# A change to a kernel

A Trainium2 kernel in raw Bass. Each change is traced through the code before it is run; then its result is given, and at the end why.

## The inputs

From the reference program:

~~~python
kernel_name = 'mk_prb_d1_jaxref_r4_b799e8'
~~~

The reference program's inputs, by name, type and shape:

~~~text
L0_attn_x: float32 [16, 1024, 256]
L0_attn_Wq: float32 [256, 256]
L0_attn_bq: float32 [256]
L0_attn_Wk: float32 [256, 256]
L0_attn_bk: float32 [256]
L0_attn_Wv: float32 [256, 256]
L0_attn_bv: float32 [256]
L0_attn_Wo: float32 [256, 256]
L0_attn_bo: float32 [256]
L0_attn_token_positions: int32 [512]
L0_ffn_W_fc: float32 [1024, 256]
L0_ffn_W_proj: float32 [256, 1024]
~~~

## The kernel

This version passes the check below. Parts that the changes do not touch are left out, as marked.

~~~python
from contextlib import ExitStack
import numpy as np
import concourse.bass as bass
from concourse import mybir
F32, F32R, BF16, I32 = mybir.dt.float32, mybir.dt.float32r, mybir.dt.bfloat16, mybir.dt.int32
ALU, ACT, AX = mybir.AluOpType, mybir.ActivationFunctionType, mybir.AxisListType
P = 128
B, S, D = 16, 1024, 256
H, DK, F = 16, 16, 1024
NF = DK // 2
THETA, LN_EPS, SCALE = 10000.0, 1e-5, 1.0 / DK ** 0.5
BETA, THRESHOLD, STEPS = 0.9, 1.0, 5
NT = S // P
G = 512
NG = S // G
KD = D // P
NFT = F // P
NTILE = H // 2
NQUAD = H // 4
VW = DK + 1
# ... lines 21 to 27 left out
NU = len(UNITS)
NUNIT = NQUAD * NU
NSLOT = 2
NSTEP = NUNIT // 2
NFC = NG * NFT
# ... lines 33 to 50 left out
RUN_AT = {n + h * NSTEP // 2: [(u + 2 * NU * h, seg) for u, seg in run] for h in range(2) for n, run in RUNS.items()}
WEIGHED = [x for n in sorted(RUN_AT) for x in RUN_AT[n]]
NSEG = len(WEIGHED)
assert len(set(WEIGHED)) == NSEG == NQUAD * sum(map(len, UNITS))
LAST_RUN = RUN_AT.pop(NSTEP)
# ... lines 56 to 59 left out
GROUP_END = {}
# ... lines 61 to 64 left out
NUMER_AT = {n: end for n, run in RUN_AT.items() for end in GROUP_END if WEIGHED[GROUP_END[end] - 1] == run[-1]}
NUMER_AT[0] = (NQUAD - 1, NG - 1)
# ... lines 67 to 93 left out
for table, count in ((MLP_AT, 2 * (NFC - 1)), (MLP_FINAL, 2 * (NFT + 1))):
# ... lines 95 to 99 left out
RELU_AT = {**expanded_at(MLP_AT, NFC), (7, 0): (0,), (7, 3): (1,)}
RELU_FINAL = {at: tuple(i + NFT for i in x) for at, x in expanded_at(MLP_FINAL, NFT).items()}
for table, items in ((RELU_AT, range(NFC)), (RELU_FINAL, range(NFT, NFC))):
# ... lines 103 to 119 left out
def spike_thresholds():
    f = np.float32
# ... lines 122 to 125 left out
            mem = f(f(f(BETA) * mem + y) - reset * f(THRESHOLD))
            spikes += bool(mem - f(THRESHOLD) > 0)
        return spikes
    edges = []
    for n in range(1, STEPS + 1):
        lo, hi = f(0), f(2)
        while np.nextafter(lo, hi) < hi:
            mid = f((lo + hi) / f(2))
            mid = mid if lo < mid < hi else np.nextafter(lo, hi)
# ... lines 135 to 141 stand in the diff
        def here():
            return (nc.sbuf_base + 31) // 32 * 32
        def sb(name, shape, dt=F32):
            return ctx.enter_context(nc.sbuf_tensor(name, shape, dt))
        def over(name, shape, dt, at):
# ... lines 147 to 153 stand in the diff
        h_at = [rot_at + 4 * KB * n for n in (0, 2, 1, 3)]
        h_sq = [over(f"h_sq{i}", [P, G], F32, at) for i, at in enumerate(h_at)]
        h_hi = [over(f"h_hi{i}", [P, G], F32R, at + 2 * KB) for i, at in enumerate(h_at)]
        h_lo = [over(f"h_lo{i}", [P, G], F32R, at) for i, at in enumerate(h_at)]
        y_sb = sb("y_sb", [P, 2, G])
        xn_at = here()
        xn = sb("xn", [P, NT, D])
        squares = over("squares", [P, 4, 2, G], BF16, xn_at)
        count = sb("count", [P, G], BF16)
        q_ring = sb("q_ring", [P, 2, 2, S], F32R)
        k_ring = sb("k_ring", [P, 2, 2, S], F32R)
        wqk_hi, wqk_lo = sb("wqk_hi", [P, KD, 4 * P], F32R), sb("wqk_lo", [P, KD, 4 * P], F32R)
        wv_hi, wv_lo = sb("wv_hi", [P, KD, D], F32R), sb("wv_lo", [P, KD, D], F32R)
        wfc_hi, wfc_lo = sb("wfc_hi", [P, KD, F], F32R), sb("wfc_lo", [P, KD, F], F32R)
        wproj_hi, wproj_lo = sb("wproj_hi", [P, NFT, D], F32R), sb("wproj_lo", [P, NFT, D], F32R)
        wo_sb = sb("wo_sb", [P, KD, D])
        table = sb("table", [P, 2, S])
        xT_hi, xT_lo = sb("xT_hi", [P, KD, S], F32R), sb("xT_lo", [P, KD, S], F32R)
        v_sb = sb("v_sb", [P, NT, H, VW])
        attn_at = here()
        attn = sb("attn", [P, KD, S])
        numer_at = here()
        numer = [sb(f"numer{i}", [P, S]) for i in range(2)]
        denom = sb("denom", [64, P])
        recip_at = here()
        recip_rows = sb("recip_rows", [P, S])
        rs = [sb(f"rs{i}", [P, 2, D]) for i in range(2)]
        fin = [sb(f"fin{i}", [P, 2, D]) for i in range(2)]
        fin += [over(f"fin{i}", [P, 2, D], F32, recip_at + 2 * KB * (i - 2)) for i in range(2, 4)]
        shift = sb("shift", [NG * H, G], F32R)
        row_max = sb("row_max", [P, NT, NG * H])
        wqk_in, wv_in, wfc_in, wproj_in = (
            over(n, shape, F32, at) for n, shape, at in (
                ("wqk_in", [P, KD, 4 * P], numer_at), ("wv_in", [P, KD, D], recip_at),
                ("wfc_in", [P, KD, F], attn_at), ("wproj_in", [P, NFT, D], probs_at)))
        sel_in = over("sel_in", [P, 5 * H], F32, probs_at + 8 * KB)
        bv_rep = over("bv_rep", [P, KD, P], F32, probs_at + 16 * KB)
        const = sb("const", [P, 2 * P])
        ident, causal = const[:, 0:P], const[:, P:2 * P]
        sel = sb("sel", [P, 5 * H], BF16)
        by_one = [sel[:, (1 - g) * H:(3 - g) * H] for g in range(NG)]
        by_one_twice = sel[:, 3 * H:5 * H]
        bqk_sb, neg_bqk = sb("bqk_sb", [P, 4]), sb("neg_bqk", [P, 4])
        bv_sb, bo_sb = sb("bv_sb", [P, KD]), sb("bo_sb", [P, D])
        stats = sb("stats", [P, NT, 6])
        mean, var, mean_gap, rstd = (sb(n, [P, NT]) for n in ("mean", "var", "mean_gap", "rstd"))
        ln_a, ln_b, neg_half = (sb(n, [P, NT]) for n in ("ln_a", "ln_b", "neg_half"))
        bound_max = sb("bound_max", [P, 1])
        q_max, k_max, k_max1, k_low, gap, gap_all = (
            sb(n, [NG * H, 1]) for n in ("q_max", "k_max", "k_max1", "k_low", "gap", "gap_all"))
        flag = sb("flag", [1, 1], I32)
        recip_dram = nc.dram_tensor("recip_dram", [KD, H // KD, S], F32, kind="Internal").ap()
        qk_dram = nc.dram_tensor("qk_dram", [B, 2, 2, 2, P, S], F32, kind="Internal").ap()
        shift_dram = nc.dram_tensor("shift_dram", [B, 2, NTILE, S], F32, kind="Internal").ap()
        acc_dram = nc.dram_tensor("acc_dram", [B, S, D], F32, kind="Internal").ap()
        pair = [ctx.enter_context(nc.psum_tensor(f"pair{i}", [P, 2, G], F32)) for i in range(4)]
        pv_bank = pair[2][:, 0, :]
        proj_bank, fc_bank = pair[2][:, 1, :], (pair[3][:, 0, :], pair[3][:, 1, :])
        v_bank = (fc_bank[0], fc_bank[1], fc_bank[0], fc_bank[1])
# ... lines 213 to 218 stand in the diff
        first_xT_bank = halves[0] + halves[1]
        first_qk_bank = (fc_bank, halves[0], halves[1], fc_bank)
        first_fc_bank = halves[0]
        first_norm_bank, bias_bank = pair[1][:, 0, :], pair[1][:, 1, 0:D]
        first_rot = rot + [over(f"first_rot{i}", [P, 2, G], F32, probs_at + (24 + 8 * i) * KB) for i in range(2)]
        first_rot_b = rot_b + [over(f"first_rot_b{i}", [P, 2, G], F32, probs_at + (28 + 8 * i) * KB) for i in range(2)]
        def sem(name):
            return ctx.enter_context(nc.semaphore(name))
        w_in = [sem(f"w_in_{n}") for n in ("qk", "v", "fc", "proj")]
        w_hi, w_lo = ([sem(f"w_{part}_{n}") for n in ("qk", "v", "fc", "proj")] for part in ("hi", "lo"))
        warm = sem("warm")
        consts_in, table_in, bias_in, wo_in = sem("consts_in"), sem("table_in"), sem("bias_in"), sem("wo_in")
        cleared, consts_done = sem("cleared"), sem("consts_done")
        bias_rep, bias_ps, bias_done = sem("bias_rep"), sem("bias_ps"), sem("bias_done")
        x_in, x_half = sem("x_in"), sem("x_half")
        sqrt_done, root_step = sem("sqrt_done"), sem("root_step")
        stats_done, var_done = sem("stats_done"), sem("var_done")
        ln_step, vec_step = sem("ln_step"), sem("vec_step")
        rstd_done, xn_done = sem("rstd_done"), sem("xn_done")
        xT_ps, xT_hi_done, xT_lo_done = sem("xT_ps"), sem("xT_hi_done"), sem("xT_lo_done")
        qk_ps, rot_even, rot_done, rot_sum = sem("qk_ps"), sem("rot_even"), sem("rot_done"), sem("rot_sum")
        plane_hi, plane_lo, sq_done = sem("plane_hi"), sem("plane_lo"), sem("sq_done")
        planes_out = [sem("planes_out0"), sem("planes_out1")]
        ring_in = [sem("ring_in0"), sem("ring_in1")]
        v_ps, v_copied = sem("v_ps"), sem("v_copied")
        v_turn, qk_turn, fc_turn, proj_turn = sem("v_turn"), sem("qk_turn"), sem("fc_turn"), sem("proj_turn")
        wo_ps, out_done = sem("wo_ps"), sem("out_done")
        fin_in = [sem(f"fin_in{n}") for n in range(4)]
        out_sent = [sem(f"out_sent{n}") for n in range(4)]
        norm_ps, bound_step, shift_used, gap_done, gap_max, flag_done = (
            sem(n) for n in ("norm_ps", "bound_step", "shift_used", "gap_done", "gap_max", "flag_done"))
        gap_clear, low_done, round_done = sem("gap_clear"), sem("low_done"), sem("round_done")
        shift_out = sem("shift_out")
        max_ps, max_done, max_step = sem("max_ps"), sem("max_done"), sem("max_step")
        exact_done, exact_out = sem("exact_done"), sem("exact_out")
        exact_ring = [sem("exact_ring0"), sem("exact_ring1")]
        fc_ps, relu_done, sq_h, h_hi_done, h_lo_done, proj_done = (
            sem(n) for n in ("fc_ps", "relu_done", "sq_h", "h_hi_done", "h_lo_done", "proj_done"))
        y_copied, spike_step, acc_done = sem("y_copied"), sem("spike_step"), sem("acc_done")
        rs_in, acc_out = ([sem(f"{n}{i}") for i in range(2)] for n in ("rs_in", "acc_out"))
        rs_biased = sem("rs_biased")
# ... lines 260 to 265 stand in the diff
        NMAX = H * NT
        QMAX = NMAX // NQUAD
        RING_DMAS = 2 * 3 * 2 + 1
        stood = sem("stood")
        def alone(eng, s, value):
            eng.wait_ge(s, value)
            eng.sem_inc(stood, 1)
        block = ctx.enter_context(nc.Block())
        def items_before(b, again):
            return (b + 1) * NFC - (0 if again else NFT)
        def halves_before(b, again):
            return (b + 1) * NG - (0 if again else 1)
# ... lines 278 to 284 left out
        def _(sp):
            def rows(t, d):
                return t[d].rearrange("(t p) d -> p t d", p=P)
            sp.dma_start(xn[:, 0:4, :], rows(x, 0)[:, 0:4, :]).then_inc(x_half, 16)
            sp.dma_start(xn[:, 4:8, :], rows(x, 0)[:, 4:8, :]).then_inc(x_in, 16)
            sp.dma_start(const[:, :], consts).then_inc(consts_in, 16)
            sp.dma_start(bqk_sb[:, :], bqk).then_inc(consts_in, 16)
            sp.dma_start(sel_in[:, :], selectors).then_inc(consts_in, 16)
            for n, dst, src in ((0, wqk_in, wqk), (2, wfc_in, wfc), (3, wproj_in, wproj), (1, wv_in, wv)):
                sp.dma_start(dst[:, :, :], src.rearrange("(k p) n -> p k n", p=P)).then_inc(w_in[n], 16)
                if n == 0:
                    sp.dma_start(table[:, :, :], tables.rearrange("t p s -> p t s")).then_inc(table_in, 16)
            sp.dma_start(bv_sb[:, :], bv).then_inc(bias_in, 16)
            sp.dma_start(bo_sb[:, :], bo.partition_broadcast(P)).then_inc(bias_in, 16)
            sp.dma_start(wo_sb[:, :, :], wo.rearrange("(k p) n -> p k n", p=P)).then_inc(wo_in, 16)
            def load_x(nb, d):
                alone(sp, norm_ps, nb + 1)
                sp.dma_start(xn[:, :, :], rows(x, d)).then_inc(x_in, 16)
            def store_planes(nb, d, u, low=rot_b * 2):
# ... lines 304 to 306 left out
                for lo, src in enumerate((planes[u % 2][:, :, :].bitcast(F32), low[u][:, :, :])):
                    sp.dma_start(qk_dram[d, is_k, lo, :, :, g * G:(g + 1) * G].rearrange("e p s -> p e s"), src
                                 ).then_inc(planes_out[u % 2], 16)
# ... lines 310 to 323 left out
            def store_shift(d, landed):
                for g in range(NG):
                    sp.dma_start(shift_dram[d].rearrange("h t s -> (h t) s")[:, g * G:(g + 1) * G],
                                 shift[g * H:(g + 1) * H, :].bitcast(F32)).then_inc(landed, 16)
            def load_rs(b, d, g, used, again, half=None):
                h = g if half is None else half
                for a in range(2):
                    if used:
                        alone(sp, acc_out[a], (b * 2 + g + again) * 16)
                    sp.dma_start(rs[a][:, :, :], rows(x, d)[:, 4 * h + 2 * a:4 * h + 2 * a + 2, :]).then_inc(rs_in[a], 16)
            def store_acc(b, d, g, a, again, half=None):
                h = g if half is None else half
                alone(sp, acc_done, (b * 2 + g + again) * 2 + a + 1)
                sp.dma_start(rows(acc_dram, d)[:, 4 * h + 2 * a:4 * h + 2 * a + 2, :], rs[a][:, :, :]
                             ).then_inc(acc_out[a], 16)
            def load_back():
                for a in range(2):
                    alone(sp, acc_out[a], B * 2 * 16)
                    alone(sp, out_sent[2 + a], 16)
                    sp.dma_start(rs[a][:, :, :], rows(out, 0)[:, 4 + 2 * a:6 + 2 * a, :]).then_inc(rs_in[a], 16)
            def store_back():
                for a in range(2):
                    alone(sp, acc_done, B * 4 + a + 1)
                    sp.dma_start(rows(out, 0)[:, 4 + 2 * a:6 + 2 * a, :], rs[a][:, :, :]).then_inc(acc_out[a], 16)
            def load_fin(b, d, again):
# ... lines 349 to 351 left out
                for n in range(4):
                    sp.dma_start(fin[n][:, :, :], rows(acc_dram, d)[:, 2 * n:2 * n + 2, :]).then_inc(fin_in[n], 16)
            def store_out(b, d, n):
                alone(sp, out_done, b * 4 + n + 1)
                sp.dma_start(rows(out, d)[:, 2 * n:2 * n + 2, :], fin[n][:, :, :]).then_inc(out_sent[n], 16)
            def gather(b, quad, last):
                k, base = quad // 2, quad % 2 * 64
                if last and quad % 2 == 0:
                    alone(sp, wo_ps, b * 4)
                alone(sp, numer_done, (b * NQUAD + quad) * 2 + 2)
                sp.dma_start(denom[base // 2:base // 2 + 32, :], numer[quad % 2][DK:P:32, :]).then_inc(denom_in, 16)
                for i in range(4):
                    sp.dma_start(attn[base + DK * i:base + DK * (i + 1), k, :],
                                 numer[quad % 2][32 * i:32 * i + DK, :]).then_inc(numer_in[k], 16)
            def spread_recip(b, k, last):
                alone(sp, recip_done, b * KD + k + 1)
                sp.dma_start(recip_dram[k].rearrange("h (c q) -> (h c) q", q=P), denom[:, :]
                             ).then_inc(recip_out, 16)
# ... lines 370 to 375 left out
                sp.dma_start(recip_rows[:, :],
                             recip_dram[k].unsqueeze(1).broadcast_to([H // KD, DK, S])
                             ).then_inc(recip_in, 16)
# ... lines 379 to 387 left out
            def opening():
# ... lines 389 to 395 left out
                alone(sp, shift_out, NG * 16)
# ... lines 397 to 401 left out
            def interval(b, att, last, more, norm, final=False, again=False, x_at=None, half=None):
                nb = b + 1
                d, nd = (b - B, nb - B) if again else (b, nb)
                for n in range(NSTEP):
                    if att and n == 0:
                        load_rs(b, d, 1, True, again, half)
                    if last and n == 0:
                        gather(b - 1, 3, True)
                    if last and n == 1:
                        spread_recip(b - 1, 1, True)
                    if att and n == 1:
                        load_ring(b, d, 1, b * 2 * NUNIT if last else None)
# ... lines 414 to 417 left out
                    if last and n in (5, 6, 7, 8):
                        store_out(b - 1, d - 1, n - 5)
                    if att and n == 6:
                        load_ring(b, d, 2, b * 2 * NUNIT + 2 * NU)
                    if att and n == 8:
                        gather(b, 0, last)
# ... lines 424 to 426 left out
                        alone(sp, shift_used, nb + 1)
                        store_shift(nd, shift_out)
                    if att and n == 10:
                        gather(b, 1, last)
                        load_ring(b, d, 3, b * 2 * NUNIT + 4 * NU)
                    if att and n == 12:
                        spread_recip(b, 0, last)
                        for a in range(2):
                            store_acc(b, d, 1, a, again, half)
# ... lines 436 to 441 stand in the diff
                    if more and n == 14:
                        for s in planes_out:
                            alone(sp, s, (nb + 1) * 4 * 16)
                        alone(sp, shift_out, (nb + 1) * NG * 16)
                        if not att:
                            sp.wait_ge(cleared, 4)
                        load_ring(nb, nd, 0, b * 2 * NUNIT + 6 * NU if att else None)
# ... lines 449 to 456 stand in the diff
                load_fin(b, d, again)
                for n in range(4):
                    store_out(b, d, n)
                for n in range(4):
                    alone(sp, out_sent[n], (b + 1) * 16)
            opening()
            interval(0, True, False, True, True, half=0)
            with nc.Fori(1, B - 2, engines=bass.OrderedEngineSet([sp.engine]), hint_back_edge=True) as b:
# ... lines 465 to 476 stand in the diff
                    interval(b - 1, False, False, True, False, again=True)
                    exact(b, b - B)
                    interval(b, True, False, False, False, again=True)
                    last_output(b, b - B, True)
        @block.gpsimd
        def _(pool):
            def chained(ins):
                ins.then_inc(ln_step, 1)
            pool.memset(neg_half[:, :], -0.5).then_inc(warm, 1)
            pool.memset(ln_b[:, :], 1.0).then_inc(warm, 1)
            pool.memset(v_sb[:, :, :, DK:VW], 1.0).then_inc(cleared, 1)
# ... lines 488 to 492 left out
            def root(xb):
# ... lines 494 to 497 left out
                chained(pool.tensor_tensor(ln_b[:, :], ln_a[:, :], ln_a[:, :], ALU.mult))
                pool.wait_ge(ln_step, base + 2)
                chained(pool.tensor_tensor(ln_b[:, :], ln_b[:, :], var[:, :], ALU.mult))
                alone(pool, ln_step, base + 3)
                chained(pool.tensor_scalar(ln_b[:, :], ln_b[:, :], -0.5, 1.5, ALU.mult, ALU.add))
                pool.wait_ge(ln_step, base + 4)
                chained(pool.tensor_tensor(ln_b[:, :], ln_b[:, :], ln_a[:, :], ALU.mult))
                alone(pool, ln_step, base + 5)
                pool.tensor_copy(rstd[:, :], ln_b[:, :]).then_inc(rstd_done, 1)
            def low_fc():
                pool.wait_ge(w_hi[2], 1)
                for k in range(KD):
                    pool.tensor_tensor(wfc_lo[:, k, :], wfc_in[:, k, :], wfc_hi[:, k, :].bitcast(F32), ALU.subtract
                                       ).then_inc(w_lo[2], 1)
            def low_proj(part):
                pool.wait_ge(w_hi[3], 1)
                at = slice(2 * part, 2 * part + 2)
                pool.tensor_tensor(wproj_lo[:, at, :], wproj_in[:, at, :], wproj_hi[:, at, :].bitcast(F32), ALU.subtract
                                   ).then_inc(w_lo[3], 1)
            def add_bias(b, g, a, again):
                pool.wait_ge(rs_in[a], (b * 2 + g + again + 1) * 16)
                for t in range(2):
                    ins = pool.tensor_tensor(rs[a][:, t, :], rs[a][:, t, :], bo_sb[:, :], ALU.add)
                ins.then_inc(rs_biased, 1)
# ... lines 522 to 532 left out
            def mask(b, n):
                at = diagonals(n)
                alone(pool, exp_done, (b * NUNIT + n) * 2 + 2)
                for m in at:
                    view = probs[BUFFER[n]][:, :, m:m + P]
                    ins = pool.affine_select(view, view, [[0, 4], [1, P]], ALU.is_ge, 0.0, base=0, channel_multiplier=-1)
                ins.then_inc(mask_done, 1)
# ... lines 540 to 591 left out
        def _(act):
            def high_xT(tb, n, banks=xT_bank):
                g, k = n // 2, n % 2
                act.wait_ge(xT_ps, tb * 4 + n + 1)
                act.activation(xT_hi[:, k, g * G:(g + 1) * G], banks[n], ACT.Copy).then_inc(xT_hi_done, 1)
            def plane_qk(nb, u, part=rot * 2):
                act.wait_ge(rot_sum, nb * 4 + u + 1)
                if u >= 2:
                    act.wait_ge(planes_out[u % 2], (nb * 2 + 1) * 2 * 16)
# ... lines 601 to 606 left out
            def take_v(b, n):
                act.wait_ge(v_ps, b * 4 + n + 1)
                act.activation(v_sb[:, 2 * n:2 * n + 2, :, 0:DK], v_bank[n].rearrange(
                    "p (t h d) -> p t h d", t=2, d=DK), ACT.Copy).then_inc(v_copied, 1)
            def first_rectify(i):
# ... lines 612 to 614 left out
                elif i < 4:
                    act.wait_ge(planes_out[i // 2], 2 * 16)
# ... lines 617 to 619 left out
                act.activation(h_sq[i % HB][:, :], first_fc_bank[i % 2], ACT.Relu).then_inc(relu_done, 1)
            def rectify(nb, item, i):
# ... lines 622 to 624 left out
                elif i == 1:
                    act.wait_ge(planes_out[0], (nb * 2 + 2) * 2 * 16)
# ... lines 627 to 629 left out
                elif i == 3:
                    act.wait_ge(planes_out[1], (nb * 2 + 2) * 2 * 16)
# ... lines 632 to 634 left out
                act.activation(h_sq[i % HB][:, :], fc_bank[i % 2], ACT.Relu).then_inc(relu_done, 1)
            def weigh(b, n, pr, last):
                before = BEFORE[n]
                if pr == 0 and (last or before >= 0):
                    act.wait_ge(pv_done, (b + before // NUNIT) * NSEG + WEIGHED_BY[before % NUNIT])
                m = 2 * n + pr
                act.wait_ge(scores_ps, b * 2 * NUNIT + m + 1)
                act.activation(probs[BUFFER[n]][:, 2 * pr:2 * pr + 2, :], pair[m % NSLOT][:, :, :],
                               ACT.Exp, scale=SCALE).then_inc(exp_done, 1)
# ... lines 644 to 708 left out
        def _(dve):
# ... lines 710 to 713 left out
            def small_constants():
# ... lines 715 to 717 left out
                dve.tensor_scalar(neg_bqk[:, :], bqk_sb[:, :], -1.0, None, ALU.mult).then_inc(consts_done, 1)
# ... lines 719 to 731 left out
            def variance(xb):
                base = xb * 6
                dve.wait_ge(stats_done, xb * NT + NT)
# ... lines 735 to 738 left out
                dve.tensor_tensor(mean_gap[:, :], mean_gap[:, :], mean_gap[:, :], ALU.mult).then_inc(vec_step, 1)
                dve.tensor_scalar(mean[:, :], mean[:, :], 0.5, None, ALU.mult).then_inc(vec_step, 1)
                dve.tensor_scalar(var[:, :], var[:, :], 1.0 / D, LN_EPS, ALU.mult, ALU.add).then_inc(vec_step, 1)
# ... lines 742 to 749 left out
            def first_root():
# ... lines 751 to 753 left out
                dve.tensor_tensor(mean_gap[:, :], rstd[:, :], rstd[:, :], ALU.mult).then_inc(root_step, 1)
                dve.wait_ge(root_step, 2)
                dve.tensor_tensor(mean_gap[:, :], mean_gap[:, :], var[:, :], ALU.mult).then_inc(root_step, 1)
                dve.wait_ge(root_step, 3)
                dve.tensor_scalar(mean_gap[:, :], mean_gap[:, :], -0.5, 1.5, ALU.mult, ALU.add).then_inc(root_step, 1)
                dve.wait_ge(root_step, 4)
                dve.tensor_tensor(rstd[:, :], rstd[:, :], mean_gap[:, :], ALU.mult).then_inc(rstd_done, 1)
            def normalise(xb, t):
                dve.wait_ge(rstd_done, xb + 1)
                dve.tensor_scalar(xn[:, t, :], xn[:, t, :], mean[:, t:t + 1], rstd[:, t:t + 1],
                                  ALU.subtract, ALU.mult).then_inc(xn_done, 1)
            def low_xT(tb, n, banks=xT_bank):
                g, k = n // 2, n % 2
                cols = slice(g * G, (g + 1) * G)
# ... lines 768 to 770 left out
            def rotate(nb, u, eo, used):
# ... lines 772 to 778 left out
                if eo == 0:
# ... lines 780 to 785 left out
                    dve.scalar_tensor_tensor(part[:, 1, :], bank, bias, sin, ALU.add, ALU.mult).then_inc(rot_even, 1)
                else:
                    if u >= 2:
                        dve.wait_ge(planes_out[u % 2], (nb * 2 + 1) * 2 * 16)
                    dve.scalar_tensor_tensor(part_b[:, 0, :], bank, neg_bias, sin, ALU.subtract, ALU.mult, reverse0=True)
                    dve.scalar_tensor_tensor(part_b[:, 1, :], bank, bias, cos, ALU.add, ALU.mult).then_inc(rot_done, 1)
            def first_rotate(u, eo):
# ... lines 793 to 799 left out
                if eo == 0:
                    dve.scalar_tensor_tensor(part[:, 0, :], bank, bias, cos, ALU.add, ALU.mult)
                    dve.scalar_tensor_tensor(part[:, 1, :], bank, bias, sin, ALU.add, ALU.mult).then_inc(rot_even, 1)
                else:
                    dve.scalar_tensor_tensor(part_b[:, 0, :], bank, neg_bias, sin, ALU.subtract, ALU.mult, reverse0=True)
                    dve.scalar_tensor_tensor(part_b[:, 1, :], bank, bias, cos, ALU.add, ALU.mult).then_inc(rot_done, 1)
# ... lines 806 to 809 left out
            def invert(b, k):
                dve.wait_ge(denom_in, (b * NQUAD + 2 * k + 2) * 16)
                dve.reciprocal(denom[:, :], denom[:, :]).then_inc(recip_done, 1)
            def divide(b, k):
                dve.wait_ge(numer_in[k], (b + 1) * 2 * 4 * 16)
                dve.wait_ge(recip_in, (b * KD + k + 1) * 16)
                dve.tensor_tensor(attn[:, k, :], attn[:, k, :], recip_rows[:, :], ALU.mult).then_inc(attn_done, 1)
            def finish(b, n, banks=o_bank):
                dve.wait_ge(fin_in[n], b * 16 + 16)
                dve.wait_ge(wo_ps, b * 4 + n + 1)
                dve.tensor_tensor(fin[n][:, :, :], banks[n].rearrange("p (t d) -> p t d", d=D), fin[n][:, :, :], ALU.add
                                  ).then_inc(out_done, 1)
# ... lines 822 to 859 left out
            def activate_h(item, i):
                dve.wait_ge(relu_done, item + i + 1)
                sq, hi = h_sq[i % HB][:, :], h_hi[i % HB][:, :]
                dve.tensor_tensor(sq, sq, sq, ALU.mult).then_inc(sq_h, 1)
                dve.wait_ge(sq_h, item + i + 1)
                dve.tensor_copy(hi, sq).then_inc(h_hi_done, 1)
            def spikes(half, added, a, s, biased=None):
                base = (half * 2 + a) * STEPS
                y = y_sb[:, a, :]
                if s == 0:
                    dve.wait_ge(y_copied, half * 2 + a + 1)
# ... lines 871 to 876 left out
                else:
# ... lines 878 to 882 left out
                    dve.scalar_tensor_tensor(
                        rs[a][:, :, :], count[:, :].rearrange("p (t d) -> p t d", d=D), 1.0 / STEPS,
                        rs[a][:, :, :], ALU.mult, ALU.add).then_inc(acc_done, 1)
            def take_y(items, group):
                dve.wait_ge(proj_done, items)
                dve.tensor_copy(y_sb[:, group % 2, :], proj_bank).then_inc(y_copied, 1)
            def take_numer(b, quad, g, last):
                dve.wait_ge(pv_done, b * NSEG + GROUP_END[quad, g])
                if g == 0 and quad % 2 == 0 and (last or quad):
                    dve.wait_ge(numer_in[0 if quad else 1], (b * 2 + quad) * 4 * 16)
                    dve.wait_ge(denom_in, (b * NQUAD + quad) * 16)
                dve.tensor_copy(numer[quad % 2][:, g * G:(g + 1) * G], pv_bank).then_inc(numer_done, 1)
            def opening():
# ... lines 896 to 939 left out
                for a in range(2):
                    alone(dve, rs_biased, a + 1)
                    dve.sem_inc(acc_done, 1)
            def interval(b, att, last, more, norm, final=False, again=False):
# ... lines 944 to 947 left out
                for at in ((n, place) for n in range(NSTEP) for place in range(PLACES)):
# ... lines 949 to 957 left out
                    if att and n and place == 2 and n in NUMER_AT:
                        take_numer(b, *NUMER_AT[n], last)
                    if last and at == INVERT_LAST:
                        invert(b - 1, 1)
# ... lines 962 to 969 left out
                    if last and place == 2 and n in O_AT:
                        finish(b - 1, O_AT[n])
# ... lines 972 to 977 left out
                    if att and at == INVERT_AT:
                        invert(b, 0)
# ... lines 980 to 988 left out
                            spikes(half_of(b, 1, final, again), B * 4 + a, a, s)
                    if more and at in SPIKES_NEXT:
                        a, s = SPIKES_NEXT[at]
                        spikes(half_of(b, 0, final, again), (nb * 2 + again) * 2 + a, a, s, nb * 4 + a + 1)
                    if norm:
                        for t in STATS_AT.get(at, ()):
                            statistics(nb + 1, t)
                        if at == VAR_AT:
# ... lines 997 to 1002 stand in the diff
                divide(b, 1)
                for n in range(4):
                    finish(b, n, end_bank)
            dve.memset(q_ring[:, :, :, :].bitcast(F32), 0.0).then_inc(cleared, 1)
            opening()
            interval(0, True, False, True, True)
            with nc.Fori(1, B - 2, engines=bass.OrderedEngineSet([dve.engine]), hint_back_edge=True) as b:
# ... lines 1010 to 1016 stand in the diff
            with dve.If(loose > 0):
                with dve.Fori(B, 2 * B) as b:
                    alone(dve, round_done, b - B + 1)
                    for t in range(NT):
                        statistics(b + 1, t)
                    variance(b + 1)
                    for t in range(NT):
                        normalise(b + 1, t)
# ... lines 1025 to 1027 left out
                    last_output(b)
        @block.tensor
        def _(pe):
            def split_product(bank, parts):
                for n, (lhsT, rhs) in enumerate(parts):
                    ins = pe.matmul(bank, lhsT, rhs, start=n == 0, stop=n == len(parts) - 1)
                return ins
            def half_rows(turn):
                return slice(turn % 2 * P // 2, (turn % 2 + 1) * P // 2)
            def transpose(b, tb, n, att, again):
                g, k = n // KD, n % KD
                pe.wait_ge(xn_done, tb * NT + 4 * g + 4)
                if n == 0 and att:
                    pe.wait_ge(y_copied, halves_before(b, again) * 2)
# ... lines 1042 to 1045 left out
                for t in range(4):
                    ins = pe.transpose(xT_bank[n][:, t * P:(t + 1) * P], xn[:, 4 * g + t, k * P:(k + 1) * P], ident)
                ins.then_inc(xT_ps, 1)
# ... lines 1049 to 1066 left out
            def query_key_products(u, turn, banks):
                g, is_k = u // 2, u % 2
                cols = slice(g * G, (g + 1) * G)
                terms = [(w, x, k) for k in range(KD) for w, x in ((wqk_hi, xT_hi), (wqk_lo, xT_hi), (wqk_hi, xT_lo))]
                for n, (w, x, k) in enumerate(terms):
                    for eo in range(2):
                        rows = half_rows(eo + turn)
                        m = slice((2 * is_k + eo) * P, (2 * is_k + eo + 1) * P)
                        ins = pe.matmul(banks[eo], w[rows, k, m], x[rows, k, cols], start=turn == 0 and n == 0,
                                        stop=turn == 1 and n == len(terms) - 1, skip_group_check=True)
                        if turn and n == len(terms) - 1:
                            ins.then_inc(qk_ps, 1)
                if turn == 0:
                    ins.then_inc(qk_turn, 1)
            PART = 12
            def value_part(m, turn, n):
                a, k, term = n // 6, n // 3 % KD, n % 3
                rows, t = half_rows(m + turn), 2 * m + a
# ... lines 1085 to 1087 left out
            def expand_part(i, turn, n, banks):
                g, f, k, term = i // ITEMS_OF_GROUP, 2 * (i % ITEMS_OF_GROUP) + n // 6, n // 3 % KD, n % 3
                rows, m, a = half_rows(i + turn), slice(f * P, (f + 1) * P), n // 6
# ... lines 1091 to 1093 left out
            def contract_part(i, turn, n):
                f, a, t, term = 2 * (i % ITEMS_OF_GROUP) + n // 6, n // 6, n // 3 % 2, n % 3
                rows = half_rows(i + turn + 1)
                hi, lo = h_hi[i % HB], h_lo[i % HB]
                h, w = ((hi, wproj_hi), (hi, wproj_lo), (lo, wproj_hi))[term]
                return pe.matmul(proj_bank[:, t * D:(t + 1) * D], h[rows, a * T2 + t * P:a * T2 + (t + 1) * P], w[rows, f, :],
                                 start=i % ITEMS_OF_GROUP == 0 and turn == 0 and n == 0,
                                 stop=i % ITEMS_OF_GROUP == ITEMS_OF_GROUP - 1 and turn == 1 and n == PART - 1,
                                 skip_group_check=True)
            def await_values(b, m, turn, again):
                if turn:
                    pe.wait_ge(v_turn, b * 4 + m + 1)
                elif m < 2:
                    pe.wait_ge(relu_done, items_before(b, again) - 1 + m)
                else:
                    pe.wait_ge(v_copied, b * 4 + m - 1)
            def await_expand(nb, item, i, turn, final, opens):
# ... lines 1111 to 1113 left out
                elif i > i0 + 1:
                    pe.wait_ge(relu_done, item + i - 1)
# ... lines 1116 to 1123 left out
            def await_contract(item, i, turn, out=None, copied=None):
# ... lines 1125 to 1129 left out
                if copied is not None and i % ITEMS_OF_GROUP == 0:
                    pe.wait_ge(y_copied, copied + i // ITEMS_OF_GROUP)
# ... lines 1132 to 1184 left out
            def multiply_out(bank, b, n):
                for a in range(2):
                    t = 2 * n + a
                    ins = split_product(bank[:, a * D:(a + 1) * D],
                                        [(attn[:, k, t * P:(t + 1) * P], wo_sb[:, k, :]) for k in range(KD)])
                ins.then_inc(wo_ps, 1)
            def output(b, n):
                if n == 0:
                    pe.wait_ge(attn_done, (b + 1) * KD)
# ... lines 1194 to 1197 left out
            def norms(nb, bank):
                pe.wait_ge(rot_done, nb * 4 + 4)
                pe.wait_ge(sq_done, nb * 4 + 4)
                for rows, w, u, first, end in (
                        (0, by_one[0], 0, True, False), (32, by_one_twice, 1, True, True), (64, by_one[1], 3, True, True),
                        (0, by_one[1], 2, False, True)):
                    for eo in range(2):
                        ins = pe.matmul(bank[rows:rows + 32, :], w, squares[:, u, eo, :], start=first and eo == 0,
                                        stop=end and eo == 1, skip_group_check=True)
                ins.then_inc(norm_ps, 1)
            def exact(nb, d):
                flat = pair[0][:, :, :].rearrange("p a q -> p (a q)")
                for m in range(NMAX):
                    h, qt = m // NT, m % NT
                    quad, tile, rows = h // 4, h // 2 % 2, slice(64 * (h % 2), 64 * (h % 2) + 64)
# ... lines 1213 to 1219 left out
                    for g in range(qt * P // G + 1):
                        w = min(G, (qt + 1) * P - g * G)
                        ins = pe.matmul(flat[:, g * G:g * G + w], q_ring[rows, slot, tile, qt * P:(qt + 1) * P],
                                        k_ring[rows, slot, tile, g * G:g * G + w], start=True, stop=True)
                    ins.then_inc(max_ps, 1)
                pe.wait_ge(max_done, (d + 1) * NMAX)
                for t in range(NT // NG):
                    for g in range(NG):
                        ins = pe.matmul(pair[0][0:NG * H, 0, t * P:(t + 1) * P], row_max[:, g * (NT // NG) + t, :], ident,
                                        start=g == 0, stop=g == NG - 1)
                ins.then_inc(max_ps, 1)
                alone(pe, exact_ring[0], (d + 1) * 2 * RING_DMAS * 16)
            def scores(b, n, pr, last, bounded):
# ... lines 1233 to 1237 left out
                if m >= NSLOT or last:
                    pe.wait_ge(exp_done, b * 2 * NUNIT + m - NSLOT + 1)
                if bounded and m == NORM_PAIR:
                    pe.wait_ge(shift_used, b + 2)
                for seg, (kt, g) in enumerate(UNITS[n % NU]):
                    to, q0 = column(n, seg), first_query(kt, g)
                    for half in range(2):
                        rows = slice(64 * half, 64 * half + 64)
                        ins = pe.matmul(pair[m % NSLOT][:, half, to:to + width(kt, g)],
                                        k_ring[rows, slot, pr, kt * P:(kt + 1) * P],
                                        q_ring[rows, slot, pr, q0:(g + 1) * G], start=True, stop=True)
                ins.then_inc(scores_ps, 1)
            def weigh(b, place, last):
# ... lines 1251 to 1253 left out
                pe.wait_ge(exp_done, b * 2 * NUNIT + 2 * n + 2)
# ... lines 1255 to 1258 left out
                if place in GROUP_START and (place or last):
                    pe.wait_ge(numer_done, b * NQUAD * NG + quad * NG + g)
                for i in range(4):
                    ins = pe.matmul(pv_bank[32 * i:32 * i + VW, q0 - g * G:G], v_sb[:, kt, 4 * quad + i, :],
                                    probs[BUFFER[n]][:, i, at:at + width(kt, g)], start=place in GROUP_START,
                                    stop=place + 1 == end, skip_group_check=True)
                ins.then_inc(pv_done, 1)
            def run(b, segments, last):
                for x in segments:
                    weigh(b, WEIGHED.index(x), last)
            def opening():
                for n in range(4):
                    pe.wait_ge(xn_done, 4 * (n // KD) + 4)
                    for t in range(4):
                        ins = pe.transpose(first_xT_bank[n][:, t * P:(t + 1) * P],
                                           xn[:, 4 * (n // KD) + t, n % KD * P:(n % KD + 1) * P], ident)
                    ins.then_inc(xT_ps, 1)
# ... lines 1276 to 1287 left out
                pe.wait_ge(bias_rep, KD)
                split_product(bias_bank, [(bv_rep[:, k, :], wo_sb[:, k, :]) for k in range(KD)]).then_inc(bias_ps, 1)
                for t in range(6, 2 * NFT - 2):
                    first_turn(t)
            def interval(b, att, last, more, norm, final=False, again=False):
# ... lines 1293 to 1296 left out
                for at in ((n, place) for n in range(NSTEP) for place in range(PLACES)):
# ... lines 1298 to 1302 left out
                    if last and at == (0, 2):
                        run(b - 1, LAST_RUN, last)
                    if att and place == 2 and n in RUN_AT:
                        run(b, RUN_AT[n], last)
                    if more and at == (NORM_AT, 2):
                        if att:
                            pe.wait_ge(exp_done, b * 2 * NUNIT + NORM_PAIR - NSLOT + 1)
                        norms(nb, norm_bank)
                    if last and place == 2 and n in O_AT:
                        output(b - 1, O_AT[n])
                    for m, turn in VALUES_AT.get(at, ()) if att else ():
                        if m < CARRIED:
                            values_and_contract(b, m, turn, again)
                        else:
                            values_together(b, m, turn, again)
                    if more and at in QK_AT:
                        u, turn = QK_AT[at]
# ... lines 1320 to 1325 stand in the diff
                for n in range(4):
                    multiply_out(end_bank[n], b, n)
            pe.wait_ge(consts_in, 16 * 3)
            opening()
            pe.wait_ge(relu_done, NFT)
            pe.wait_ge(bias_done, 1)
            pe.wait_ge(shift_used, 1)
            pe.wait_ge(w_lo[1], 1)
            pe.wait_ge(cleared, 4)
            interval(0, True, False, True, True)
            with nc.Fori(1, B - 2, engines=bass.OrderedEngineSet([pe.engine]), hint_back_edge=True) as b:
# ... lines 1337 to 1343 stand in the diff
                with pe.Fori(B, 2 * B) as b:
                    alone(pe, round_done, b - B + 1)
                    interval(b - 1, False, False, True, False, again=True)
                    exact(b, b - B)
                    interval(b, True, False, False, False, again=True)
                    last_output(b)
def rotary_tables():
    inv_freq = (np.float32(1.0) / np.float32(THETA) ** (np.arange(0, DK, 2, dtype=np.float32) / np.float32(DK))).astype(np.float32)
    angles = np.arange(S, dtype=np.float32)[None, :] * inv_freq[:, None]
    rows = np.tile(np.repeat(np.arange(NF), NTILE), 2)
    return np.stack([np.cos(angles), np.sin(angles)]).astype(np.float32)[:, rows, :]
def fixed_masks():
    i = np.arange(P)
    ident = (i[:, None] == i[None, :]).astype(np.float32)
    causal = np.where(i[None, :] <= i[:, None], 0.0, MASKED).astype(np.float32)
    head = i // 64 * NTILE + i % NTILE
    mine = (head[:, None] == np.arange(H)[None, :]).astype(np.float32)
# ... lines 1361 to 1366 stand in the diff
    a = {n.split("_", 1)[1]: np.ascontiguousarray(inputs[n]) for n in inputs}
    half, freq, tile = (v.ravel() for v in np.meshgrid(np.arange(2), np.arange(NF), np.arange(NTILE), indexing="ij"))
    column = (2 * tile + half) * DK + 2 * freq
    order = [column, column + 1]
    laid = {
        "x": a["attn_x"],
        "wqk": np.concatenate([a[w][o].T for w in ("attn_Wq", "attn_Wk") for o in order], axis=1),
        "bqk": np.stack([a[v][o] for v in ("attn_bq", "attn_bk") for o in order], axis=1),
        "wv": a["attn_Wv"].T,
        "bv": a["attn_bv"].reshape(KD, P).T,
        "wfc": a["ffn_W_fc"].T,
        "wproj": a["ffn_W_proj"].T,
        "wo": a["attn_Wo"].T,
        "bo": a["attn_bo"],
# ... lines 1381 to 1386 stand in the diff
    for name, v in laid.items():
        v = np.ascontiguousarray(v)
        arrays[f"in_{name}"] = v
        args.append(nc.dram_tensor(f"in_{name}", v.shape, mybir.dt.from_np(v.dtype), kind="ExternalInput").ap())
    args.append(nc.dram_tensor("out", (B, S, D), F32, kind="ExternalOutput").ap())
    layer_kernel(nc, *args)
    r = _run(nc, [arrays], core_ids=[0])
    return r.results[0]["out"]
~~~

## The check

Each version is built for the chip and then run in the instruction-level simulator with its race detector on. The run must end, and the outputs must be finite and agree with the reference within bounds. A version can fail by a data race, a semaphore race, a deadlock, NaN or inf, wrong values, a read of memory that it has not written, or a refusal by the build. The simulator fills memory that was never written with NaN and refuses most reads of bytes that still belong to an earlier tile.

## Change 1, to the kernel above

~~~diff
--- before.py
+++ after.py
@@ -135,7 +135,7 @@
             lo, hi = (lo, mid) if count(mid) >= n else (mid, hi)
         edges.append(float(lo))
     return edges
-def layer_kernel(nc, x, wqk, bqk, wv, bv, wfc, wproj, wo, bo, tables, consts, selectors, out):
+def layer_kernel(nc, x, wqk, bqk, wv, bv, wfc, wproj, wo, bo, tables, consts, selectors, spread, out):
     edges = spike_thresholds()
     with ExitStack() as ctx:
         KB = 1024
@@ -147,7 +147,9 @@
             return nc.alloc_sbuf_tensor_at(name, shape, dt, offset=at)
         probs_at = here()
         probs = [sb(f"probs{i}", [P, 4, G]) for i in range(NPB)]
+        planes_at = here()
         planes = [sb(f"planes{i}", [P, 2, G], F32R) for i in range(2)]
+        spread_sb = over("spread_sb", [64, NT, P], F32, planes_at)
         rot_at = here()
         rot = [sb(f"rot{i}", [P, 2, G]) for i in range(2)]
         rot_b = [sb(f"rot_b{i}", [P, 2, G]) for i in range(2)]
@@ -213,6 +215,7 @@
         xT_bank = (proj_bank, fc_bank[0], fc_bank[1], proj_bank)
         qk_bank = fc_bank
         o_bank = (proj_bank, proj_bank, proj_bank, proj_bank)
+        share_bank = (pair[1][:, 0, :], pair[1][:, 1, :])
         end_bank = (fc_bank[0], fc_bank[1], proj_bank, pair[0][:, 0, :])
         norm_bank = pair[0][:, 0, :]
         halves = [(pair[i][:, 0, :], pair[i][:, 1, :]) for i in range(2)]
@@ -260,6 +263,7 @@
         scores_ps, exp_done, mask_done, pv_done = (
             sem(n) for n in ("scores_ps", "exp_done", "mask_done", "pv_done"))
         numer_done = sem("numer_done")
+        spread_in, share_ps, last_attn = sem("spread_in"), sem("share_ps"), sem("last_attn")
         numer_in = [sem("numer_in0"), sem("numer_in1")]
         denom_in, recip_done = sem("denom_in"), sem("recip_done")
         recip_out, recip_in, attn_done = sem("recip_out"), sem("recip_in"), sem("attn_done")
@@ -436,6 +440,9 @@
                     if more and n == 12:
                         load_rs(nb, nd, 0, att, again)
                     if final and n == 13:
+                        for s in planes_out:
+                            alone(sp, s, B * 4 * 16)
+                        sp.dma_start(spread_sb[:, :, :], spread).then_inc(spread_in, 16)
                         load_back()
                     if att and n == 14:
                         gather(b, 2, last)
@@ -449,8 +456,24 @@
                     if more and n == 17:
                         for a in range(2):
                             store_acc(nb, nd, 0, a, again)
+                    if final and n == 16:
+                        load_last_fin(b)
                     if final and n == 17:
                         store_back()
+            def load_last_fin(b):
+                for n in range(4):
+                    alone(sp, out_sent[n], b * 16)
+                for a in range(2):
+                    alone(sp, acc_out[a], (b * 2 + 2) * 16)
+                alone(sp, attn_done, b * KD + 1)
+                for n in range(4):
+                    sp.dma_start(fin[n][:, :, :], rows(acc_dram, b)[:, 2 * n:2 * n + 2, :]).then_inc(fin_in[n], 16)
+            def closing(b):
+                gather(b, 3, False)
+                for n in range(4):
+                    store_out(b, b, n)
+                for n in range(4):
+                    alone(sp, out_sent[n], (b + 1) * 16)
             def last_output(b, d, again):
                 gather(b, 3, True)
                 spread_recip(b, 1, True)
@@ -465,12 +488,14 @@
                 interval(b, True, True, True, True)
             interval(B - 2, True, True, True, True, x_at=0)
             interval(B - 1, True, True, False, False, final=True)
-            last_output(B - 1, B - 1, False)
+            closing(B - 1)
             for a in range(2):
                 alone(sp, acc_out[a], (B * 2 + 1) * 16)
             alone(sp, flag_done, 1)
             loose = sp.value_load(flag[0:1, 0:1], min_val=0, max_val=1)
             with sp.If(loose > 0):
+                sp.sem_inc(recip_out, 16)
+                sp.sem_inc(recip_in, 16)
                 with sp.Fori(B, 2 * B) as b:
                     sp.sem_inc(round_done, 1)
                     sp.dma_start(xn[:, :, :], rows(x, b - B)).then_inc(x_in, 16)
@@ -997,6 +1022,20 @@
                             variance(nb + 1)
                         for t in XN_AT.get(at, ()):
                             normalise(nb + 1, t)
+            def divide_last(b, g):
+                dve.wait_ge(share_ps, g + 1)
+                if g == 0:
+                    dve.wait_ge(numer_in[1], (b + 1) * 2 * 4 * 16)
+                cols = slice(g * G, (g + 1) * G)
+                dve.tensor_tensor(attn[:, 1, cols], attn[:, 1, cols], share_bank[g], ALU.mult
+                                  ).then_inc(attn_done if g else last_attn, 1)
+            def closing(b):
+                take_numer(b, *NUMER_AT[0], True)
+                invert(b, 1)
+                divide_last(b, 0)
+                divide_last(b, 1)
+                for n in range(4):
+                    finish(b, n, end_bank)
             def last_output(b):
                 take_numer(b, *NUMER_AT[0], True)
                 invert(b, 1)
@@ -1010,7 +1049,7 @@
                 interval(b, True, True, True, True)
             interval(B - 2, True, True, True, True)
             interval(B - 1, True, True, False, False, final=True)
-            last_output(B - 1)
+            closing(B - 1)
             raise_flag()
             alone(dve, flag_done, 1)
             loose = dve.value_load(flag[0:1, 0:1], min_val=0, max_val=1)
@@ -1320,6 +1359,35 @@
                         query_key(nb, u, turn, tb)
                     for t in turns.get(at, ()) if more or final else ():
                         mlp_turn(b, nb, item, t, last, final, again)
+            def multiply_half(b, n, k):
+                for a in range(2):
+                    t = 2 * n + a
+                    ins = pe.matmul(end_bank[n][:, a * D:(a + 1) * D], attn[:, k, t * P:(t + 1) * P], wo_sb[:, k, :],
+                                    start=k == 0 and a == 0, stop=k == 1 and a == 1, skip_group_check=True)
+                return ins
+            def share(b, g):
+                for c in range(4 * g, 4 * g + 4):
+                    ins = pe.matmul(share_bank[g][:, c % 4 * P:(c % 4 + 1) * P], spread_sb[:, c, :], denom[:, :], start=True,
+                                    stop=True)
+                ins.then_inc(share_ps, 1)
+            def closing(b):
+                run(b, LAST_RUN, True)
+                pe.wait_ge(attn_done, b * KD + 1)
+                pe.wait_ge(exp_done, (b + 1) * 2 * NUNIT)
+                pe.wait_ge(relu_done, (b + 1) * NFC)
+                pe.wait_ge(y_copied, (b + 1) * NG * 2)
+                for n in range(4):
+                    multiply_half(b, n, 0)
+                pe.wait_ge(spread_in, 16)
+                pe.wait_ge(recip_done, (b + 1) * KD)
+                for g in range(2):
+                    share(b, g)
+                for n in range(4):
+                    if n == 0:
+                        pe.wait_ge(last_attn, 1)
+                    if n == 2:
+                        pe.wait_ge(attn_done, (b + 1) * KD)
+                    multiply_half(b, n, 1).then_inc(wo_ps, 1)
             def last_output(b):
                 run(b, LAST_RUN, True)
                 pe.wait_ge(attn_done, (b + 1) * KD)
@@ -1337,7 +1405,7 @@
                 interval(b, True, True, True, True)
             interval(B - 2, True, True, True, True)
             interval(B - 1, True, True, False, False, final=True)
-            last_output(B - 1)
+            closing(B - 1)
             alone(pe, flag_done, 1)
             loose = pe.value_load(flag[0:1, 0:1], min_val=0, max_val=1)
             with pe.If(loose > 0):
@@ -1361,6 +1429,10 @@
     zero = np.zeros_like(mine)
     sel = [zero, mine, zero, mine, mine]
     return np.concatenate([ident, causal], axis=1), np.concatenate(sel, axis=1)
+def shares():
+    heads = H // KD
+    mine = np.repeat(np.eye(heads, dtype=np.float32), DK, axis=1)
+    return np.einsum("pc,hm->hpcm", np.eye(NT, dtype=np.float32), mine).reshape(heads * NT, NT, P)
 def kernel(**inputs):
     import concourse.bacc as _bacc
     from concourse.bass_utils import run_bass_kernel_spmd as _run
@@ -1381,6 +1453,7 @@
         "tables": rotary_tables(),
         "consts": fixed_masks()[0],
         "selectors": fixed_masks()[1],
+        "spread": shares(),
     }
     nc = _bacc.Bacc("TRN2", target_bir_lowering=False, num_devices=1, dynamic_dma_scratch_size=1024)
     arrays, args = {}, []
~~~

### Trace

1. Hunks in order.
- Signature: `spread` added before `out`.
- `planes_at` and `spread_sb` [64, NT, P] F32, placed over `planes`.
- `share_bank`: both banks of `pair[1]`.
- Semaphores `spread_in`, `share_ps`, `last_attn`.
- SP, final, n==13: waits on `planes_out`, then loads `spread_sb`.
- SP, final, n==16: `load_last_fin`; also new `closing`.
- SP tail: `closing(B - 1)`; `sem_inc` of `recip_out` and `recip_in` inside the If.
- DVE: `divide_last`, `closing`, call swapped.
- PE: `multiply_half`, `share`, `closing`, call swapped.
- Host: `shares()` and the key "spread".

2. Argument order and shape. `laid` ends tables, consts, selectors, spread, and `out` is appended afterwards, which matches the signature. `shares()`: heads = H // KD = 8, `mine` is [8, 128], and the einsum result hpcm is [8, 8, 8, 128], reshaped to (64, 8, 128) float32. That equals `spread_sb`'s shape, so the DMA sizes agree.

3. Does `spread_sb` stay inside `planes`? It takes 8*128*4 = 4096 bytes per partition, and `planes[0]` is 2*512*4 = 4096. It covers exactly `planes[0]`; `rot_at` does not move and SBUF does not grow.

4. Can the load overwrite `planes[0]` while it is still in use? `store_planes` sends two DMAs per u on `planes_out[u % 2]`; two u's per parity make 4*16 per batch. Batches 0 to B-1 give B*64, which is the value of `alone(sp, s, B * 4 * 16)`. The planes of batch 15 are made in `interval(B - 2)`, and that interval's own n==14 already waited `(nb + 1) * 4 * 16` = 1024. Squares are also settled: PE `norms` waits `sq_done`, and SP earlier waits `shift_used`. The body of `store_planes` before its DMAs is left out. `interval(B - 1)` has more=False, so no new planes are made. The load is ordered by those waits.

5. Is the arithmetic of `share` right? `gather` puts numer rows 16, 48, 80, 112 (4 x 1024) into 32 rows of `denom`, so head i chunk c lands in row base//2 + 8*i + c, that is 8*h + c. `spread[8h + p, c, m]` is 1 where p == c and m // 16 == h. The matmul gives out[m, q] = denom[8*(m//16) + c, q]. `attn` row is base + 16*i + dk, so its head is m // 16; the column s = 128*c + q lies in bank c // 4 at c % 4 * P. First c=0: bank 0 columns 0..127; middle c=4: bank 1 columns 0..127; last c=7: bank 1 columns 384..511. It is correct.

6. Does repeated `start=True` in one share bank spoil earlier columns? The Trainium skill's PSUM page says a first matmul clears bits over the whole bank, not data. Each column block is a complete single-matmul group, so nothing accumulates afterwards and the data stays.

7. `multiply_half` accumulation. For bank n: k=0,a=0 starts and clears the bank's bits, writing columns 0..255; k=0,a=1 has start False onto clear bits of columns 256..511, hence overwrites. Then k=1 adds to both. Between them only `share` runs, in `pair[1]`, while `end_bank` is both banks of `pair[3]`, `pair[2][:, 1]` and `pair[0][:, 0]`. No other start touches those banks, so partial sums survive.

8. Are the target banks free?
- `pair[0]` and `pair[1]`: `exp_done >= (b + 1) * 2 * NUNIT` means every score was read.
- `fc_bank`: relu. Items at the start of interval b are (b+1)*16 - 8 per `items_before`; the final interval runs items NFT to NFC, ending at (b+1)*16 = 256, the value waited.
- `proj_bank`: `y_copied`. One half is done by (b+1)*NG - 1 per `halves_before`. `store_back` waits `acc_done` B*4 + a + 1, and the opening's two `sem_inc` are not spike halves, so real halves are 2B and copies 4B = 64 = (b + 1)*NG*2. Reachable inside the final interval, before DVE enters `closing`.

9. Deadlock in the tail? PE issues `run(b, LAST_RUN, True)` first, so `pv_done` lets DVE `take_numer` finish. SP `gather(b, 3, False)` follows `numer_done`; quad 3 is odd, so the flag's extra wait did not apply anyway. Then `denom_in` lets `invert(b, 1)` raise `recip_done` to 2B = 32, and PE's `(b + 1) * KD` = 32 is met. `share_ps` 1, 2 release `divide_last`; `last_attn` 1 releases n=0,1 (columns 0..511), `attn_done` 32 releases n=2,3. Each n increments `wo_ps`, so `finish` sees b*4 + n + 1. The chain runs without a cycle.

10. `load_last_fin` before the earlier users are done? `fin[2]` and `fin[3]` lie over `recip_rows`. `attn_done >= b * KD + 1` = 31 is met only by `divide(b, 0)`, its last reader, and `spread_recip(b, 1)` is no longer issued. Old fin contents: `out_sent[n] >= b * 16` = 240, fifteen stores. The data: `acc_out[a] >= 512`, which is 2B stores per a; `store_back` comes at n==17, later on SP.

11. Could SP stall at n==16? The exact place of `divide(b, 0)` is left out, yet the old tail only divided k=1, so it lies in the interval. It needs gathers 0, 1 and the first `recip_in`, issued at n 8 to 12 or in unprinted lines nearby; `load_back` at n 13 is earlier as well. Nothing DVE needs before it is visible after n==16.

12. Operand legality and ordering in `divide_last`. One PSUM input and one SBUF input, output in place in SBUF fp32: allowed on VectorE. g=0 waits `numer_in[1]` = 16*128, all gathers of k=1 for sixteen batches; g=1 follows on the same queue. DVE reading `pair[1]` bank 0 while PE writes bank 1 touches different banks. PE's read of `attn[:, 0, :]` beside gather writes into `attn[:, 1, :]` is disjoint.

13. Loose branch: the skipped `spread_recip(B-1, 1)` would have added 16 to `recip_out` and `recip_in`; the two `sem_inc` restore that. `attn_done`, `wo_ps`, `out_done`, `fin_in` totals equal the old ones. Three added semaphores bring the printed total to somewhat over a hundred, below the 256 on the core, of which some are reserved.

14. Weighing. Spread data, bank reuse, counts and in-place division all close. The riskiest new access is the load of `fin[2]`, `fin[3]` over `recip_rows`, closed by `alone(sp, attn_done, b * KD + 1)`; next is the split accumulation, closed by `start=k == 0 and a == 0`. The remaining doubt lies in left-out lines. The forecast is a pass.

Verdict before the run: it passes the check (chance of passing: 85 in 100).

### Result

The version passed the check. It also gave the right result on a Trainium2 chip.

## Why change 1 passed

A near version failed with a data race:

~~~text
PsumBankConflict: PSUM bank conflict (core 0): PE WRITE(pair2) and the earlier DVE READ(pair2) both use PSUM bank 5, partitions 0-31, and nothing orders them: the earlier instruction is DVE instruction #2119 and engine PE is only synchronized with DVE instructions through #2118.
Prior Instruction I-6144 : DVE TensorCopy wait:S[proj_done]>=256 out=[dt.float32@y_sb_set+512:[[1024, 128], [1, 512]]] in=[dt.float32@pair2_set+512:[[1024, 128], [1, 512]]]  update:S[y_copied]++1
[cut]
~~~

From that version to this one:

~~~diff
--- before.py
+++ after.py
@@ -1375,4 +1375,6 @@
                 pe.wait_ge(attn_done, b * KD + 1)
                 pe.wait_ge(exp_done, (b + 1) * 2 * NUNIT)
+                pe.wait_ge(relu_done, (b + 1) * NFC)
+                pe.wait_ge(y_copied, (b + 1) * NG * 2)
                 for n in range(4):
                     multiply_half(b, n, 0)
~~~

The change starts the last output product early. `last_output` on PE waited `attn_done` at `(b + 1) * KD` = 32, an increment DVE issues after all its work in the final interval. `closing` waits only `b * KD + 1` = 31, from the division of `attn[:, 0, :]`, which does not cover a later `take_y`.

`multiply_half(b, 2, 0)` writes `end_bank[2]`, which is `proj_bank`, the second bank of `pair[2]`. DVE's `dve.tensor_copy(y_sb[:, group % 2, :], proj_bank)` still reads it. The near version lacked the two added waits, and the message names this pair: PE WRITE on bank 5 against I-6144, waiting `proj_done` >= 256 and incrementing `y_copied`, with PE synchronized only through DVE #2118 while the read is #2119. PE had waited for 31, so the division that gave it is #2118 or an earlier DVE instruction; the message does not say which.

`pe.wait_ge(y_copied, (b + 1) * NG * 2)` waits for 64, the last copy: 31 halves before this interval plus one, two copies each. `relu_done` at 256 guards the `fc_bank` halves against ACT's reads; its absence alone was not run. The rule is in the message (nothing orders the two accesses to one bank), and the Trainium skill's PSUM page says such a collision raises an error and corrupts data.

The trace in hindsight. The forecast was right. Step 8 decided it: it asked whether each target bank was free and closed `proj_bank` with `y_copied` at 64, recounted as 32 halves of two copies, and `fc_bank` with `relu_done` at 16 * 16 = 256. It did not say that the old 32 on `attn_done` had covered this before, and step 14 ranked the fin load as riskiest, though the near version broke at `proj_bank`. Step 11 rested on left-out lines for the place of `divide(b, 0)`, and step 4 on the left-out start of `store_planes`; the pass settles both for the simulator. The chip's right result is one reported outcome.

To carry over. When a tail is split so that PE starts on a lower semaphore value, list every PSUM bank it now writes early and find, for each, a wait on that bank's last reader that the old higher value used to cover.
